# A change to a kernel

A Trainium2 kernel in raw Bass. Each change is traced through the code before it is run; then its result is given, and at the end why.

## The inputs

From the reference program:

~~~python
kernel_name = 'mk_early_fusion_d4_tok_img1024_r4_9e746f'
~~~

The reference program's inputs, by name, type and shape:

~~~text
x: float32 [16, 3, 96, 96]
txt: float32 [16, 77, 256]
L0_tok_W1: float32 [768, 256]
L0_tok_b1: float32 [256]
L0_tok_W2: float32 [256, 256]
L0_tok_b2: float32 [256]
L0_attn_W_dt: float32 [256, 256]
L0_attn_b_dt: float32 [256]
L0_attn_W_B: float32 [16, 256]
L0_attn_W_C: float32 [16, 256]
L0_attn_D_param: float32 [256]
L0_attn_A_log: float32 [256, 16]
L0_attn_gamma: float32 [256]
L0_attn_beta: float32 [256]
L0_ffn_gate_w: float32 [15, 256]
L0_ffn_fc1_w: float32 [15, 512, 256]
L0_ffn_fc1_b: float32 [15, 512]
L0_ffn_geglu_mult: float32 [15, 256]
L0_ffn_fc2_w: float32 [15, 256, 256]
L0_ffn_fc2_b: float32 [15, 256]
L0_ffn_s_fc1_w: float32 [1024, 256]
L0_ffn_s_fc1_b: float32 [1024]
L0_ffn_s_geglu_mult: float32 [512]
L0_ffn_s_fc2_w: float32 [256, 512]
L0_ffn_s_fc2_b: float32 [256]
L1_attn_W_f: float32 [768, 256]
L1_attn_b_f: float32 [768]
L1_attn_W_down: float32 [256, 384]
L1_ffn_W_fc: float32 [1024, 256]
L1_ffn_ln_w: float32 [1024]
L1_ffn_ln_b: float32 [1024]
L1_ffn_W_proj: float32 [256, 1024]
L2_attn_W_theta: float32 [64, 256]
L2_attn_W_phi: float32 [64, 256]
L2_attn_W_g: float32 [256, 256]
L2_ffn_w_gate: float32 [1024, 256]
L2_ffn_w_up: float32 [1024, 256]
L2_ffn_w_down: float32 [256, 1024]
L3_attn_params: float32 [16, 136]
L3_attn_Wv: float32 [256, 256]
L3_attn_bv: float32 [256]
L3_attn_Wo: float32 [256, 256]
L3_attn_bo: float32 [256]
L3_ffn_w_router: float32 [256, 8]
L3_ffn_w1: float32 [8, 256, 1024]
L3_ffn_b1: float32 [8, 1024]
L3_ffn_w2: float32 [8, 1024, 256]
L3_ffn_b2: float32 [8, 256]
~~~

## The kernel

This version passes the check below. Parts that the changes do not touch are left out, as marked.

~~~python
import numpy as np
import concourse.bass as bass
from concourse import mybir
from contextlib import ExitStack
F32 = mybir.dt.float32
F16 = mybir.dt.float16
I32 = mybir.dt.int32
U32 = mybir.dt.uint32
ALU = mybir.AluOpType
ACT = mybir.ActivationFunctionType
AX = mybir.AxisListType
NB = 16
L = 113
LP = 36
D = 256
KC = D // 128
# ... lines 17 to 20 left out
WS = 64.0
# ... lines 22 to 30 left out
    def __init__(self, eng, sem, base=0):
        self.eng, self.sem, self.base, self.n = eng, sem, base, 0
# ... lines 33 to 38 left out
    def __init__(self, nc, name):
        self.nc, self.name, self.ctx, self.sems = nc, name, ExitStack(), []
    def __enter__(self):
        return self
    def sb(self, name, shape, dt=F32):
        return self.ctx.enter_context(self.nc.sbuf_tensor(f"{self.name}_{name}", shape, dt))
    def ps(self, name, shape, dt=F32):
        return self.ctx.enter_context(self.nc.psum_tensor(f"{self.name}_{name}", shape, dt))
    def sem(self, name):
        number = Stage.available.pop(0)
        self.sems.append(self.nc.alloc_semaphore(f"{self.name}_{name}", number))
        return self.sems[-1]
# ... lines 51 to 60 left out
def split_weights(st, core, loads, again=()):
    bufs, sems = [], []
    names, again = [load[0] for load in loads], dict(again)
    for name, dram, hi, lo in loads:
        bufs.append(bufs[names.index(again[name])] if name in again else st.sb(f"{name}_f32", list(dram.shape)))
        sems.append(st.sem(f"{name}_landed"))
    hi_done = st.sem("weights_hi")
    ready = st.sem("weights_split")
    def on_sync(sp):
        for (name, dram, hi, lo), buf, landed in zip(loads, bufs, sems):
# ... lines 71 to 74 left out
        for (name, dram, hi, lo), buf, landed in zip(loads, bufs, sems):
# ... lines 76 to 78 left out
        for n, ((name, dram, hi, lo), buf) in enumerate(zip(loads, bufs)):
# ... lines 80 to 83 left out
    def __init__(self, nc):
        self.nc, self.ctx = nc, ExitStack()
    def sb(self, name, shape, dt=F32):
        return self.ctx.enter_context(self.nc.sbuf_tensor(name, shape, dt, side="right"))
# ... lines 88 to 90 left out
    def __init__(self, st, tag, loads):
        self.loads = loads
        self.buf = [st.sb(f"{tag}_{load[0]}_f32", list(load[1].shape)) for load in loads]
        self.landed = [st.sem(f"{tag}_{load[0]}_landed") for load in loads]
        self.hi_done = st.sem(f"{tag}_hi")
    def load(self, sp):
        for (name, dram, hi, lo), buf, landed in zip(self.loads, self.buf, self.landed):
            sp.dma_start(buf[:], dram).then_inc(landed, 16)
    def high(self, act, n):
        act.wait_ge(self.landed[n], 16)
        act.activation(self.loads[n][2], self.buf[n][:], ACT.Copy, scale=WS).then_inc(self.hi_done, 1)
    def low(self, dve, n):
        dve.wait_ge(self.hi_done, n + 1)
        dve.scalar_tensor_tensor(self.loads[n][3], self.buf[n][:], WS, self.loads[n][2], ALU.mult, ALU.subtract)
class Ternary:
    def __init__(self, st, tag, mats, floor, depth):
        self.mats, self.floor, self.depth, M = mats, floor, depth, len(mats)
        self.buf = [st.sb(f"{tag}_buf{i}", list(mats[0][0].shape)) for i in range(depth)]
# ... lines 109 to 112 left out
        self.landed = [st.sem(f"{tag}_landed{i}") for i in range(M)]
# ... lines 114 to 116 left out
    def load(self, queue, i):
        need(queue, self.made, 2 * (i + 1 - self.depth))
        queue.dma_start(self.buf[i % self.depth][:], self.mats[i][0]).then_inc(self.landed[i], 16)
# ... lines 120 to 130 left out
        dram, out, scale = self.mats[i]
# ... lines 132 to 138 left out
        cols = slice(h * n, (h + 1) * n)
# ... lines 140 to 154 left out
    def __init__(self, early):
        FC = self.FC
        self.s1_hi, self.s1_lo = (early.sb(f"shared_{n}", [128, KC, 2 * FC * 128], F16) for n in ("s1_hi", "s1_lo"))
        self.s2_hi, self.s2_lo = (early.sb(f"shared_{n}", [128, FC, D], F16) for n in ("s2_hi", "s2_lo"))
        self.b1 = early.sb("shared_b1", [128, 2 * FC])
        self.b2_hi, self.b2_lo = early.sb("shared_b2_hi", [1, D], F16), early.sb("shared_b2_lo", [1, D], F16)
class GruWeights:
    EC = 3
    def __init__(self, early):
        EC = self.EC
        self.wf_hi, self.wf_lo = (early.sb(f"gru_{n}", [128, KC, 2 * EC * 128], F16) for n in ("wf_hi", "wf_lo"))
        self.wd_hi, self.wd_lo = (early.sb(f"gru_{n}", [128, EC, D], F16) for n in ("wd_hi", "wd_lo"))
        self.bf, self.nbf = early.sb("gru_bf", [128, 2 * EC]), early.sb("gru_nbf", [128, 2 * EC])
class GeluWeights:
    FC, HF = 8, 1024
    def __init__(self, early):
        self.wq, self.wp = early.sb("bg_wq", [128, KC, self.HF], F16), early.sb("bg_wp", [128, self.FC, D], F16)
        self.scales = early.sb("bg_scales", [128, 2])
        self.lnw, self.lnb = early.sb("bg_lnw", [128, self.FC]), early.sb("bg_lnb", [128, self.FC])
class LinearWeights:
    Z = 64
    def __init__(self, early):
        self.wt_hi, self.wt_lo = (early.sb(f"la_{n}", [128, KC, self.Z], F16) for n in ("wt_hi", "wt_lo"))
        self.wg_hi, self.wg_lo = (early.sb(f"la_{n}", [128, KC, self.Z + D], F16) for n in ("wg_hi", "wg_lo"))
class GluWeights:
    FC, HF = 8, 1024
    def __init__(self, early):
        self.wg, self.wu = (early.sb(f"glu_{n}", [128, KC, self.HF], F16) for n in ("wg", "wu"))
        self.wd = early.sb("glu_wd", [128, self.FC, D], F16)
        self.scales = early.sb("glu_scales", [128, 3])
class AttentionWeights:
    H, HG = 16, 4
    def __init__(self, early):
# ... lines 188 to 196 left out
class PrepareShared:
    def __init__(self, st, d, w, g):
# ... lines 199 to 202 left out
        self.small, self.scaled, self.gained = st.sem("s_small"), st.sem("s_scaled"), st.sem("s_gained")
# ... lines 204 to 261 left out
class PrepareMiddle:
    def __init__(self, st, d, gru, la, mha):
# ... lines 264 to 272 left out
        self.small, self.negated = st.sem("mid_small"), st.sem("mid_negated")
# ... lines 274 to 285 left out
class PrepareLate:
    def __init__(self, st, d, glu, mha):
        self.mha = mha
        self.glu = Ternary(st, "glu", [(d["w_gate"], flat(glu.wg), glu.scales[:, 0:1]),
                                       (d["w_up"], flat(glu.wu), glu.scales[:, 1:2]),
                                       (d["w_dn"], flat(glu.wd), glu.scales[:, 2:3])],
                           lambda dve, out, tot, inv: dve.tensor_scalar(out, tot, inv, 1e-5, ALU.mult, ALU.max), 3)
        self.row, self.heads = st.sb("row", [128, 1], I32), st.sb("heads", [128, mha.H], F16)
        self.numbered, self.masks, self.made = st.sem("numbered"), st.sem("row_masks"), st.sem("spread_made")
# ... lines 295 to 303 left out
        for half in range(8):
# ... lines 305 to 331 left out
    pe.matmul(out, w_hi, x_hi, start=start, stop=False)
    pe.matmul(out, w_hi, x_lo, start=False, stop=False)
# ... lines 334 to 350 left out
def stage_tokens(nc, core, d, m):
    PC = 6
    NP = NB * LP
    HP = NP // 2
    with Stage(nc, "tok") as st:
        pt_hi, pt_lo = st.sb("pt_hi", [128, PC, NP], F16), st.sb("pt_lo", [128, PC, NP], F16)
        w1_hi, w1_lo = st.sb("w1_hi", [128, PC, D], F16), st.sb("w1_lo", [128, PC, D], F16)
        w2_hi, w2_lo = st.sb("w2_hi", [128, KC, D], F16), st.sb("w2_lo", [128, KC, D], F16)
# ... lines 359 to 370 left out
        mw = MoeWeights(st, m, d, 4)
# ... lines 372 to 379 left out
        with nc.Block() as block:
# ... lines 381 to 389 left out
            def _(act):
                w_act(act)
                act.wait_ge(consts, 16)
                for n, (c, s) in enumerate(units):
                    act.wait_ge(hid_ready, n + 1)
                    act.activation(g[:, c, s * HP:(s + 1) * HP], hid[n % 2][:, 0:HP], ACT.Silu, bias=b1[:, c:c + 1],
                                   scale=1.0 / (WS * WS)).then_inc(hid_free, 1)
# ... lines 397 to 473 left out
def stage_features(nc, core, name, src, affine=None, full=None):
    with Stage(nc, name) as st:
        xr = [st.sb(f"xr{u}", [L, GB, D]) for u in range(2)]
        tp = [[st.ps(f"tp{u}{c}", [128, 512]) for c in range(KC)] for u in range(2)]
        normed, tp_ready, hi_done = st.sem("normed"), st.sem("tp_ready"), st.sem("hi_done")
# ... lines 479 to 481 left out
        with nc.Block() as block:
# ... lines 483 to 517 left out
            def _(act):
                for i in range(NG // 2):
                    for u in range(2):
                        for c in range(KC):
                            cols = bass.ds(i * (2 * GT) + u * GT, GT)
                            act.wait_ge(tp_ready, i * 4 + (u * KC + c + 1))
                            if affine is not None:
                                act.activation(core.xt_hi[:, c, cols], tp[u][c][:, 0:GT], ACT.Identity,
                                               bias=affine[1][:, c:c + 1],
                                               scale=affine[0][:, c:c + 1]).then_inc(hi_done, 1)
                            else:
                                act.activation(core.xt_hi[:, c, cols], tp[u][c][:, 0:GT], ACT.Copy).then_inc(hi_done, 1)
def stage_norm_twice(nc, core, d_row):
    with Stage(nc, "twice") as st:
# ... lines 532 to 535 left out
        landed, normed, counted = st.sem("skip_landed"), st.sem("normed"), st.sem("counted")
# ... lines 537 to 575 left out
def need(eng, sem, value):
    if not isinstance(value, int) or value > 0:
        eng.wait_ge(sem, value)
def stage_ssm_inputs(nc, core, d, ssm):
    with Stage(nc, "ssmin") as st:
# ... lines 581 to 584 left out
        row, low = st.sb("row", [128, 1], I32), st.sb("low", [128, 1])
# ... lines 586 to 591 left out
        landed, numbered, masks = st.sem("landed"), st.sem("numbered"), st.sem("masks")
# ... lines 593 to 599 left out
        with nc.Block() as block:
# ... lines 601 to 635 left out
            def _(act):
# ... lines 637 to 643 left out
                for i in range(NG):
                    for c in range(KC):
                        act.wait_ge(pd_ready, i * 2 + (c + 1))
                        act.activation(az[c][:], pd[c][:, 0:GT], ACT.Abs, bias=b_dt[:, c:c + 1],
                                       scale=1.0 / WS).then_inc(pd_abs, 1)
# ... lines 649 to 687 left out
def stage_ssm_scan(nc, core, ssm):
    R = 4
    UN = KC * NS
    with Stage(nc, "scan") as st:
        bx, hs, ch = ([st.sb(f"{n}{r}", [128, GT]) for r in range(R)] for n in ("bx", "hs", "ch"))
        ct, yt = ([st.sb(f"{n}{r}", [128, GT]) for r in range(2)] for n in ("ct", "yt"))
        pb, py = ([st.ps(f"{n}{j}", [128, 512]) for j in range(2)] for n in ("pb", "py"))
# ... lines 695 to 702 left out
        with nc.Block() as block:
# ... lines 704 to 756 left out
            def _(act):
                act.wait_ge(zeroed, KC)
                def copy_out(q):
                    for c in range(KC):
                        act.wait_ge(summed, q * UN + (UN - KC + c + 1))
                        need(act, turned, q * KC)
                        act.activation(yt[c][:], py[c][:, 0:GT], ACT.Copy).then_inc(y_out, 1)
                def body(q, behind):
                    cols = bass.ds(q * GT, GT)
                    for n in range(NS):
                        act.wait_ge(c_ready, q * NS + (n + 1))
                        need(act, weighed, q * UN + KC * (n - 1))
                        act.activation(ct[n % 2][:], pc[:, 0:GT], ACT.Copy).then_inc(c_copied, 1)
                        for c in range(KC):
                            u = n * KC + c
                            need(act, scanned, q * UN + (u + 1 - KC))
                            act.activation(abar[c][:, 0:GT].rearrange("p (b t) -> p b t", t=L)[:, :, 1:L],
                                           ssm.dt[:, c, cols].rearrange("p (b t) -> p b t", t=L)[:, :, 1:L],
                                           ACT.Exp, scale=ssm.a[:, c * NS + n:c * NS + n + 1]).then_inc(decay, 1)
# ... lines 776 to 780 left out
            def _(dve):
                for c in range(KC):
                    dve.memset(abar[c][:, 0:GT].rearrange("p (b t) -> p b t", t=L)[:, :, 0:1], 0.0).then_inc(zeroed, 1)
                def add_y(q, c):
                    dve.wait_ge(turned, q * KC + (c + 1))
                    b = bass.ds(q * GB, GB)
                    half = slice(c * 128, (c + 1) * 128)
# ... lines 788 to 810 left out
class At:
    def __init__(self, i, c, n=4):
        self.i, self.c, self.n, self.j = i, c, n, i * n + c
# ... lines 814 to 817 left out
def steps(eng, n, body):
    for c in range(n % 4):
        body(At(0, c))
    with eng.Fori(0, n // 4) as i:
        for c in range(4):
            body(At(i, n % 4 + c))
PACK = 6
class Moe:
    def __init__(self, name, experts, picks, in_chunks, hid_chunks, gelu, mult, norm):
        self.name, self.E, self.K, self.NF, self.FH = name, experts, picks, in_chunks, hid_chunks
        self.gelu, self.mult, self.norm = gelu, mult, norm
        self.blocks = (picks * T + 127 * experts) // 128
        self.blocks += 1 - self.blocks % 2
        self.words = -(-self.blocks // PACK)
        self.halves = 2 if KC * in_chunks * 128 > 1024 else 1
        self.steps = experts * self.halves
    def buffers(self, nc, ctx, weights):
        def sb(name, shape, dt, ctx=ctx):
            return ctx.enter_context(nc.sbuf_tensor(f"{self.name}_{name}", shape, dt))
# ... lines 837 to 839 left out
        self.ids, self.expert = sb("ids", [128, self.blocks], U32), sb("expert", [1, self.blocks], I32)
        self.packed = sb("packed", [1, self.words], I32)
        self.w1_hi, self.w1_lo = (sb(n, [128, self.E, KC, self.NF * 128], F16, weights) for n in ("w1_hi", "w1_lo"))
        self.w2_hi, self.w2_lo = (sb(n, [128, self.E, self.FH, D], F16, weights) for n in ("w2_hi", "w2_lo"))
        self.rows = nc.dram_tensor(f"{self.name}_rows", [T, D], F32, kind="Internal").ap()
        self.out = nc.dram_tensor(f"{self.name}_out", [self.blocks * 128, D], F32, kind="Internal").ap()
    def first(self, e, k, f):
        at, n = 2 * (k * self.NF + f) * 128, KC * self.NF * 256
        return [w[:].rearrange("p e k n -> p (e k n)").bitcast(mybir.dt.uint8)[:, bass.ds(e * n + at, 256)].bitcast(F16)
                for w in (self.w1_hi, self.w1_lo)]
    def second(self, e, f):
        at, n = 2 * f * D, self.FH * 2 * D
        return [w[:].rearrange("p e f n -> p (e f n)").bitcast(mybir.dt.uint8)[:, bass.ds(e * n + at, 2 * D)].bitcast(F16)
                for w in (self.w2_hi, self.w2_lo)]
class MoeWeights:
    def __init__(self, st, m, d, depth):
        self.m, self.d, self.depth = m, d, depth
        self.n1 = KC * m.NF * 128
        self.buf = [st.sb(f"wbuf{p}", [128, (self.n1 + m.FH * D) // m.halves]) for p in range(depth)]
        self.landed, self.hi_done, self.lo_done = ([st.sem(f"w_{n}{p}") for p in range(depth)]
                                                   for n in ("landed", "hi", "lo"))
# ... lines 861 to 866 stand in the diff
    def parts(self, at, w1, w2):
        m, n1, buf = self.m, self.n1, self.buf[at.of(self.depth)[0]]
        if m.halves == 2:
            half, expert = at.of(2)
            return [((w1, w2)[half][:, bass.ds(expert, 1), :], buf[:], None)]
        e = bass.ds(at.j, 1)
        return [(w1[:, e, :], buf[:, 0:n1], None)] + [
            (w2[:, e, f * D:(f + 1) * D], buf[:, n1 + f * D:n1 + (f + 1) * D],
             self.gain[:, e, f:f + 1].rearrange("p a b -> p (a b)")) for f in range(m.FH)]
    def load_small(self, sp):
        m, d = self.m, self.d
        if m.mult:
            sp.dma_start(self.gain[:].rearrange("p e f -> p (e f)"), d[m.name + "mult"]).then_inc(self.small, 16)
        sp.dma_start(m.b1[:], d[m.name + "b1"]).then_inc(self.small, 16)
        sp.dma_start(self.router[:], d[m.name + "router"]).then_inc(self.small, 16)
    def load(self, sp, at):
        b, uses = at.of(self.depth)
        sp.wait_ge(self.lo_done[b], uses)
        sp.dma_start(self.buf[b][:].rearrange("p (a n) -> p a n", a=1),
                     self.d[self.m.name + "w"][:, bass.ds(at.j, 1), :]).then_inc(self.landed[b], 16)
    def high(self, act, at):
        b, uses = at.of(self.depth)
        act.wait_ge(self.landed[b], uses * 16 + 16)
        for dst, src, g in self.parts(at, self.w1h, self.w2h):
            ins = act.activation(dst, src.rearrange("p (a n) -> p a n", a=1), ACT.Copy if g is None
                                 else ACT.Identity, scale=WS if g is None else g)
        ins.then_inc(self.hi_done[b], 1)
    def scale_small(self, dve):
        m = self.m
        dve.wait_ge(self.small, 48 if m.mult else 32)
        if m.mult:
            dve.tensor_scalar(self.gain[:], self.gain[:], WS, None, ALU.mult).then_inc(self.ready, 1)
            dve.tensor_scalar(m.b1[:, :, 0:m.NF // 2], m.b1[:, :, 0:m.NF // 2], WS, None,
                              ALU.mult).then_inc(self.ready, 1)
        else:
            dve.tensor_scalar(m.b1[:], m.b1[:], WS, None, ALU.mult).then_inc(self.ready, 2)
        dve.tensor_scalar(m.router_hi[:], self.router[:], WS, None, ALU.mult).then_inc(self.ready, 1)
        dve.wait_ge(self.ready, 3)
        dve.scalar_tensor_tensor(m.router_lo[:], self.router[:], WS, m.router_hi[:], ALU.mult,
                                 ALU.subtract).then_inc(self.ready, 1)
        dve.wait_ge(self.ready, 4)
    def low(self, dve, at):
        b, uses = at.of(self.depth)
        dve.wait_ge(self.hi_done[b], uses + 1)
        for (dst, src, g), (hi, _, _) in zip(self.parts(at, self.w1l, self.w2l),
                                             self.parts(at, self.w1h, self.w2h)):
# ... lines 913 to 918 stand in the diff
    with Stage(nc, m.name + "r") as st:
        six = st.sb("six", [L, NB, 6])
        s, dd, var, sd = (st.sb(n, [L, NB]) for n in ("s", "dd", "var", "sd"))
        xr = [st.sb(f"xr{r}", [L, GB, D]) for r in range(XR)]
        parts = [st.sb(f"parts{u}", [L, GB, 2, D], F16) for u in range(2)]
        prob, part = st.sb("prob", [L, NB, E]), st.sb("part", [L, NB, E])
        top, rsum = st.sb("top", [L, NB]), st.sb("rsum", [L, NB])
        vals, idx, idxf = st.sb("vals", [L, NB, 8]), st.sb("idx", [L, NB, 8], U32), st.sb("idxf", [L, NB, 8])
        iota_e, iota_n = st.sb("iota_e", [L, E]), st.sb("iota_n", [L, N])
        iota_p, token = st.sb("iota_p", [L, 128], F16), st.sb("token", [L, NB])
        below = st.sb("below", [L, L], F16)
        hot = [st.sb(f"hot{k}", [L, NB, E]) for k in range(K)]
        many = st.sb("many", [L, NB, E], F16)
        tot, run, keep = st.sb("tot", [L, E, NB]), st.sb("run", [L, E, NB]), st.sb("keep", [L, E, NB])
        cnt_i, nblk = st.sb("cnt_i", [L, E], I32), st.sb("nblk", [L, E])
        bend, base, one_e = st.sb("bend", [L, E]), st.sb("base", [L, E]), st.sb("one_e", [L, E])
        rank, slotf = st.sb("rank", [L, NB, E]), st.sb("slotf", [L, NB, K])
        lane_i, block_i = st.sb("lane_i", [L, NB, K], I32), st.sb("block_i", [L, NB, K], I32)
        lane, blockf = st.sb("lane", [L, NB, K]), st.sb("blockf", [L, NB, K])
        W = m.words
        past, passed = st.sb("past", [L, E]), st.sb("passed", [L, 1])
        owner, place, word = st.sb("owner", [1, W, PACK]), st.sb("place", [1, W, PACK]), st.sb("word", [1, W])
# ... lines 941 to 947 left out
        normed, tp_ready, hi_done, lo_done, row_hi, row_lo = (
            st.sem(n) for n in ("normed", "tp_ready", "hi_done", "lo_done", "row_hi", "row_lo"))
# ... lines 950 to 956 left out
        with nc.Block() as block:
            @block.gpsimd
            def _(pool):
# ... lines 960 to 973 left out
                for c in range(PACK):
                    pool.memset(place[:, :, c:c + 1], 16.0 ** c).then_inc(places, 1)
                for q in range(NG):
                    pool.wait_ge(row_hi, q + 1)
                    pool.tensor_tensor(parts[q % 2][:, :, 1, :], xr[q % XR][:], parts[q % 2][:, :, 0, :],
                                       ALU.subtract).then_inc(row_lo, 1)
# ... lines 980 to 990 left out
            def _(pe):
# ... lines 992 to 1001 left out
                def logits(q):
                    pe.wait_ge(lo_done, (q + 1) * KC)
# ... lines 1004 to 1031 left out
            def _(act):
                def root(half):
                    g = slice(half * HB, (half + 1) * HB)
                    act.wait_ge(var_ready, half + 1)
                    act.activation(sd[:, g], var[:, g], ACT.Sqrt, bias=core.eps[0:L, :],
                                   scale=1.0 / D).then_inc(sd_ready, 1)
                def row_high(q):
                    act.wait_ge(normed, (q + 1) * GB)
                    need(act, stored[q % 2], q // 2 * (16 * len(ROWS)))
                    act.activation(parts[q % 2][:, :, 0, :], xr[q % XR][:], ACT.Copy).then_inc(row_hi, 1)
                def high(q):
                    for c in range(KC):
                        act.wait_ge(tp_ready, q * KC + c + 1)
                        act.activation(core.xt_hi[:, c, q * GT:(q + 1) * GT], tp[q % 2][c][:, 0:GT],
                                       ACT.Copy).then_inc(hi_done, 1)
# ... lines 1047 to 1059 left out
                act.activation(prob[:], part[:], ACT.Exp, scale=1.0 / WS).then_inc(exped, 1)
# ... lines 1061 to 1070 left out
            def _(dve):
# ... lines 1072 to 1097 left out
                def low(q, c):
                    cols = slice(q * GT, (q + 1) * GT)
                    dve.wait_ge(hi_done, q * KC + c + 1)
                    dve.tensor_tensor(core.xt_lo[:, c, cols], tp[q % 2][c][:, 0:GT], core.xt_hi[:, c, cols],
                                      ALU.subtract).then_inc(lo_done, 1)
# ... lines 1103 to 1199 left out
def stage_experts(nc, core, m, d, prepare=None):
    N, NF, FH = m.blocks, m.NF, m.FH
    with Stage(nc, m.name + "x") as st:
# ... lines 1203 to 1213 left out
        py = [st.ps(f"py{p}", [128, 512]) for p in two]
# ... lines 1215 to 1222 left out
        with nc.Block() as block:
# ... lines 1224 to 1249 left out
            def _(pe):
                words = nc.values_load_multi_w_load_instructions(
                    m.packed[0:1, 0:m.words], engines=[mybir.EngineType.PE], min_val=0, max_val=16 ** PACK - 1)[1]
                def expert(n):
# ... lines 1254 to 1300 left out
            def _(act):
# ... lines 1302 to 1316 left out
                def high(n):
# ... lines 1318 to 1350 left out
            def _(dve):
# ... lines 1352 to 1366 left out
                def low(n):
                    p, r = n % 2, n % 3
                    dve.wait_ge(a_ready[p], n // 2 + 1)
                    dve.wait_ge(hi_ready[p], n // 2 + 1)
                    if n >= 3:
                        dve.wait_ge(y_ready[(n - 3) % 2], (n - 3) // 2 + 1)
                    dve.tensor_tensor(a_lo[r][:], act32[p][:], a_hi[r][:], ALU.subtract).then_inc(lo_ready[p], 1)
# ... lines 1374 to 1416 left out
class Combine:
    def __init__(self, st, m):
        self.m = m
        self.got = [[st.sb(f"got{j}{k}", [128, D]) for k in range(m.K)] for j in range(GB)]
        self.gathered = [st.sem(f"gathered{j}") for j in range(GB)]
        self.added, self.picks_added = st.sem("added"), st.sem("picks_added")
# ... lines 1423 to 1465 left out
def stage_shared(nc, core, d, m, w, middle):
    FC = w.FC
    with Stage(nc, "shared") as st:
# ... lines 1469 to 1480 left out
        with nc.Block() as block:
# ... lines 1482 to 1520 left out
            def _(act):
                def high(q, f):
                    n = q * FC + f
                    act.wait_ge(a_ready, n + 1)
                    if f == 0 and q >= 2:
                        act.wait_ge(o_ready[0], (q - 1) * 2)
                        act.wait_ge(o_ready[1], (q - 1) * 2)
                    act.activation(a_hi[q % 2][:, f, :], a32[n % R][:], ACT.Copy).then_inc(hi_ready, 1)
                for q in range(NG):
                    for f in range(FC):
# ... lines 1531 to 1534 left out
                        act.activation(gate[n % R][:], pg[n % R][:, 0:GT], ACT.Gelu, bias=b1[:, FC + f:FC + f + 1],
                                       scale=1.0 / WS).then_inc(gated, 1)
# ... lines 1537 to 1541 left out
            def _(dve):
                def low(q, f):
                    n = q * FC + f
                    dve.wait_ge(hi_ready, n + 1)
                    dve.tensor_tensor(a_lo[q % 2][:, f, :], a32[n % R][:], a_hi[q % 2][:, f, :],
                                      ALU.subtract).then_inc(lo_ready, 1)
                    combine.add(dve, core, q, f)
                def add(q):
                    for j in range(GB):
                        p, b = j % 2, q * GB + j
                        dve.wait_ge(combine.added, b + 1)
                        dve.wait_ge(o_ready[p], q * 2 + (j // 2 + 1))
                        dve.scalar_tensor_tensor(core.h[:, b, :], po[p][:], 1.0 / (WS * WS), core.h[:, b, :],
                                                 ALU.mult, ALU.add).then_inc(o_free[p], 1)
# ... lines 1556 to 1571 left out
def stage_gru(nc, core, d, w, late):
    EC = w.EC
    LS = L + 1
    with Stage(nc, "gru") as st:
# ... lines 1576 to 1588 left out
        N = NG * EC
        unit = lambda n: divmod(n, EC)
        groups = lambda t: t.rearrange("p (b t) -> p b t", t=L)
        with nc.Block() as block:
# ... lines 1593 to 1628 left out
            def _(act):
                act.wait_ge(edges, 4)
                def gates(n):
# ... lines 1632 to 1634 left out
                    act.activation(keep[p][:, :, 1:LS], groups(pk[p][:, 0:GT]), ACT.Sigmoid, bias=nbf[:, e:e + 1],
                                   scale=-1.0 / WS)
                    act.activation(zg[p][:], pk[p][:, 0:GT], ACT.Sigmoid, bias=bf[:, e:e + 1], scale=1.0 / WS)
                    act.wait_ge(x_ready, n + 1)
                    act.activation(sx[p][:], px[p][:, 0:GT], ACT.Sigmoid, bias=bf[:, EC + e:EC + e + 1],
                                   scale=1.0 / WS)
                    act.activation(rx[p][:], px[p][:, 0:GT], ACT.Relu, bias=bf[:, EC + e:EC + e + 1],
                                   scale=1.0 / WS).then_inc(sig_ready, 1)
# ... lines 1643 to 1674 left out
                def add(q, tiles):
                    for j in tiles:
                        p2, b = j % 2, q * GB + j
                        dve.wait_ge(o_ready[p2], q * 2 + (j // 2 + 1))
                        dve.scalar_tensor_tensor(core.h[:, b, :], po[p2][:], 1.0 / WS, core.h[:, b, :],
                                                 ALU.mult, ALU.add).then_inc(o_free[p2], 1)
# ... lines 1681 to 1696 left out
def stage_bit_gelu(nc, core, d, w):
    FC, HF = 8, 1024
    wq, wp, lnw, lnb = w.wq, w.wp, w.lnw, w.lnb
    with Stage(nc, "bgm") as st:
# ... lines 1701 to 1704 left out
        half = st.sb("half", [L, 1])
# ... lines 1706 to 1728 left out
        with nc.Block() as block:
# ... lines 1730 to 1770 left out
            def _(act):
# ... lines 1772 to 1776 left out
                def features(q, u, f):
# ... lines 1778 to 1782 left out
                    act.activation(full[f % 2][:], pt[f % 2][:, 0:GT], ACT.Identity, bias=lnb[:, f:f + 1],
                                   scale=lnw[:, f:f + 1]).then_inc(full_ready, 1)
# ... lines 1785 to 1899 left out
                def add(q, j):
                    p = j % 2
                    dve.wait_ge(o_ready[p], q * 2 + (j // 2 + 1))
                    b = bass.ds(q * GB + j, 1)
                    dve.tensor_tensor(core.h[:, b, :], po[p][:, 0:D].unsqueeze(1), core.h[:, b, :],
                                      ALU.add).then_inc(o_free[p], 1)
# ... lines 1906 to 1921 left out
def stage_bit_glu(nc, core, d, w):
    FC, HF = 8, 1024
    with Stage(nc, "glu") as outer:
# ... lines 1925 to 1927 left out
        with Stage(nc, "gluq") as st:
# ... lines 1929 to 1935 left out
            with nc.Block() as block:
# ... lines 1937 to 1970 left out
                def _(act):
                    for q in range(NG):
                        for c in range(KC):
                            act.wait_ge(t_ready, q * KC + c + 1)
                            act.activation(xq[:, c, q * GT:(q + 1) * GT].rearrange("p (j t) -> p j t", t=L),
                                           pt[q % 2][c][:].rearrange("p (j t) -> p j t", t=128)[:, :, 0:L],
                                           ACT.Copy).then_inc(copied[q % 2], 1)
        with Stage(nc, "glum") as st:
# ... lines 1979 to 1992 left out
            with nc.Block() as block:
# ... lines 1994 to 2036 left out
                def _(act):
                    def gate(at):
                        p = at.of(2)[0]
                        act.activation(dg[p][:].unsqueeze(1), deq[:, bass.ds(at.j, 1), 0:1],
                                       ACT.Copy).then_inc(dg_done, 1)
                        act.wait_ge(dg_done, at.j + 1)
                        for s_ in range(2):
                            act.wait_ge(g_ready, at.j * 2 + (s_ + 1))
                            need(act, gu_done, at.j * 2)
                            act.activation(s[s_][:], pg[s_][:], ACT.Silu, scale=dg[p][:]).then_inc(silu_done, 1)
                    def copy_turned(at):
# ... lines 2048 to 2050 left out
                        act.activation(qt[p][:, :, 0:L], pt[p][:, :, 0:L], ACT.Copy).then_inc(copied[p], 1)
# ... lines 2052 to 2060 left out
                def _(dve):
                    def step(at, behind):
# ... lines 2063 to 2081 left out
                        dve.tensor_scalar(qi[p][:], gu[p][:], MAGIC, 127.0, ALU.subtract, ALU.min).then_inc(quant, 1)
                    def add(at):
                        (p, before), b = at.of(2), bass.ds(at.j, 1)
                        dve.wait_ge(o_ready[p], before + 1)
                        dve.scalar_tensor_tensor(core.h[:, b, :], po[p][:].unsqueeze(1), dq[p][:], core.h[:, b, :],
                                                 ALU.mult, ALU.add).then_inc(o_free[p], 1)
# ... lines 2088 to 2094 left out
def stage_attention(nc, core, d, m, w):
# ... lines 2096 to 2098 left out
    with Stage(nc, "mha") as st:
# ... lines 2100 to 2112 left out
        rec, o = st.sb("rec", [128, KC * L]), st.sb("o", [128, KC * L])
        ot_hi, ot_lo = (st.sb(n, [128, KC * L], F16) for n in ("ot_hi", "ot_lo"))
        pu = st.ps("pu", [128, 512])
        pvo = st.ps("pvo", [L, 2, D])
# ... lines 2117 to 2124 stand in the diff
             "ones_set", "u_ready", "q_ready", "ac_ready", "v_ready", "v_out", "s1_ready", "maxed",
             "peaks_ready", "mt_ready", "qm_ready", "am_ready", "s2_ready", "exped", "pv_done", "rec_ready", "o_made",
             "oh_ready", "ol_ready", "out_ready", "h_added"))
        heads = lambda t: t[:, 0:HG * L].rearrange("p (h t) -> p h t", t=L)
        def turns(eng, prologue, turn):
            prologue()
            for j in range(NB + 1):
                turn(At(0, j, 2), j < NB, j + 1 < NB, j + 2 < NB, j > 0)
        with nc.Block() as block:
# ... lines 2134 to 2140 stand in the diff
                    pool.memset(t[:], 0.0).then_inc(ones_set, 1)
                pool.wait_ge(ones_set, 3)
                pool.memset(unit[:, :, 0:HD], 1.0).then_inc(ones_set, 1)
                with pool.Fori(0, NB) as j:
                    for g in range(4):
                        pool.wait_ge(p_high, j * 4 + (g + 1))
                        pool.tensor_tensor(prob_lo[g][:], prob[g % 2][:], prob_hi[g][:],
                                           ALU.subtract).then_inc(p_low, 1)
            @block.tensor
            def _(pe):
                def project_u(j):
                    need(pe, ac_ready, j)
                    cols = bass.ds(j * L, L)
                    for c in range(H // HG):
                        last = mm3(pe, pu[:, c * L:(c + 1) * L], wl_hi[:, c, :], wl_lo[:, c, :],
                                   core.xt_hi[:, c // 2, cols], core.xt_lo[:, c // 2, cols], True, True)
# ... lines 2157 to 2163 stand in the diff
                            wv_lo[:, k, :], k == 0, False)
                    pe.matmul(pvo[:, 0, :], core.ones16[0:1, 0:L], bv_hi[:], start=False, stop=False)
                    pe.matmul(pvo[:, 0, :], core.ones16[0:1, 0:L], bv_lo[:], start=False,
                              stop=True).then_inc(v_ready, 1)
                def first_pass(j, p, g):
# ... lines 2169 to 2178 left out
                def turn_peaks(j):
                    need(pe, peaks_ready, j + 1)
                    need(pe, am_ready, j)
                    pe.transpose(pt[:], peaks8[:].rearrange("p a h -> p (a h)"),
                                 core.ident[0:L, 0:L]).then_inc(mt_ready, 1)
# ... lines 2184 to 2198 left out
                def weigh_v(j, p, g):
# ... lines 2200 to 2208 left out
                    for n, (v, prob_part) in enumerate(terms):
                        for c in range(HG):
# ... lines 2211 to 2213 left out
                            half = KC + k if v is None else k
# ... lines 2215 to 2217 left out
                def project_out(j):
                    need(pe, ol_ready, j + 1)
                    need(pe, h_added, j)
                    need(pe, v_out, min(j + 2, NB) if isinstance(j, int) else j + 2)
# ... lines 2222 to 2227 left out
                def prologue():
                    project_u(0)
                    project_v(0)
                    project_u(1)
                    for g in (0, 2):
                        first_pass(0, 0, g)
                    turn_peaks(0)
                def turn(at, now, ahead1, ahead2, behind):
# ... lines 2236 to 2261 stand in the diff
                def take_q(j):
                    act.wait_ge(u_ready, j + 1)
                    need(act, ac_ready, j)
                    act.activation(q[:], heads(pu), ACT.Identity, scale=to_q[:]).then_inc(q_ready, 1)
                def take_v(j):
                    act.wait_ge(v_ready, j + 1)
                    need(act, pv_done, j * 4)
                    act.activation(v_hi[:, :, 0:HD], pvo[:, 0, :].rearrange("p (h e) -> p h e", e=HD), ACT.Copy,
                                   scale=1.0 / WS).then_inc(v_high, 1)
                def take_qm(j):
                    act.wait_ge(mt_ready, j + 1)
                    need(act, am_ready, j)
                    act.activation(qm[:], pt[:], ACT.Identity, scale=to_qm[:]).then_inc(qm_ready, 1)
                def exponential(j, g):
                    act.wait_ge(s2_ready, j * 4 + (g + 1))
                    need(act, p_low, j * 4 + (g - 1))
                    act.activation(prob[g % 2][:], heads(s2[g % 2]), ACT.Exp, scale=0.25).then_inc(exped, 1)
                def round_prob(j, g):
                    act.wait_ge(exped, j * 4 + (g + 1))
                    need(act, pv_done, j * 4 + (g - 3))
                    act.activation(prob_hi[g][:], prob[g % 2][:], ACT.Copy).then_inc(p_high, 1)
                def take_o(j):
                    act.wait_ge(o_made, j + 1)
                    need(act, out_ready, j)
                    act.activation(ot_hi[:], o[:], ACT.Copy).then_inc(oh_ready, 1)
                def prologue():
                    for j in range(2):
                        take_q(j)
                    take_qm(0)
                def turn(at, now, ahead1, ahead2, behind):
                    j, p = at.j, at.c % 2
                    if now:
# ... lines 2294 to 2317 stand in the diff
                def split_u(j, p):
                    dve.wait_ge(q_ready, j + 1)
                    need(dve, s2_ready, j * 4 - 4)
                    dve.scalar_tensor_tensor(same[p][:], heads(pu), to_same[:], q[:], ALU.mult, ALU.subtract)
                    dve.scalar_tensor_tensor(cross[p][:], heads(pu), to_cross[:], q[:], ALU.mult,
                                             ALU.add).then_inc(ac_ready, 1)
                def split_v(j):
                    dve.wait_ge(v_high, j + 1)
                    dve.scalar_tensor_tensor(v_lo[:, :, 0:HD], pvo[:, 0, :].rearrange("p (h e) -> p h e", e=HD), 1.0 / WS,
                                             v_hi[:, :, 0:HD], ALU.mult, ALU.subtract).then_inc(v_out, 1)
                def maxima(j, p, g):
                    dve.wait_ge(s1_ready, j * 4 + (g + 1))
                    if g == 0:
                        need(dve, peaks_ready, j - 1)
                    dve.tensor_reduce(out=peak[p][:].rearrange("p (c g) -> p g c", g=HG)[:, g, :], in_=heads(s1[g % 2]), op=ALU.max,
                                      axis=AX.X).then_inc(maxed, 1)
# ... lines 2334 to 2338 left out
                def split_peaks(j, p):
                    dve.wait_ge(qm_ready, j + 1)
                    need(dve, s2_ready, j * 4 - 4)
                    dve.scalar_tensor_tensor(am[p][:], pt[:], low_row[:], qm[:], ALU.mult,
                                             ALU.subtract).then_inc(am_ready, 1)
# ... lines 2344 to 2350 left out
                def split_o(j):
                    dve.wait_ge(oh_ready, j + 1)
                    need(dve, out_ready, j)
                    dve.tensor_tensor(ot_lo[:], o[:], ot_hi[:], ALU.subtract).then_inc(ol_ready, 1)
                def add(j):
                    dve.wait_ge(out_ready, j + 1)
                    b = bass.ds(j, 1)
                    dve.scalar_tensor_tensor(core.h[:, b, :], pvo[:, 1, :].unsqueeze(1), 1.0 / WS, core.h[:, b, :],
                                             ALU.mult, ALU.add).then_inc(h_added, 1)
                def prologue():
                    for j in range(2):
                        split_u(j, j)
                    for g in range(4):
                        maxima(0, 0, g)
                    repeat_peaks(0, 0)
                    split_peaks(0, 0)
                    mw.scale_small(dve)
# ... lines 2368 to 2393 stand in the diff
        ssm = Core()
        sb = lambda n, s, dt=F32: ctx.enter_context(nc.sbuf_tensor(f"ssm_{n}", s, dt))
        ssm.dt, ssm.dx = sb("dt", [128, KC, T]), sb("dx", [128, KC, T])
        ssm.bc, ssm.a = sb("bc", [128, T], F16), sb("a", [128, KC * NS])
# ... lines 2398 to 2410 left out
        core = Core()
        def sb(name, shape, dt=F32):
            return ctx.enter_context(nc.sbuf_tensor(name, shape, dt))
        core.h = sb("h", [L, NB, D])
        core.xt_hi, core.xt_lo = sb("xt_hi", [128, KC, T], F16), sb("xt_lo", [128, KC, T], F16)
        core.ident, core.ident16 = sb("ident", [128, 128]), sb("ident16", [128, 128], F16)
        core.ones16, core.eps = sb("ones16", [128, 128], F16), sb("eps", [128, 1])
        core.mean, core.rstd = sb("mean", [L, NB]), sb("rstd", [L, NB])
        core.gate = nc.alloc_semaphore("gate", Stage.available.pop(0))
# ... lines 2420 to 2456 left out
def stage_load(nc, name, pairs):
    with Stage(nc, name) as st:
        s = st.sem("landed")
# ... lines 2460 to 2465 left out
def kmajor(w):
    K, N = w.shape
# ... lines 2468 to 2472 left out
    rows, cols = np.tril_indices(HD)
# ... lines 2474 to 2479 left out
        for half in range(2):
# ... lines 2481 to 2490 left out
def layout(i):
# ... lines 2492 to 2494 left out
    B, C, H, W = x.shape
# ... lines 2496 to 2541 left out
~~~

## The check

Each version is built for the chip and then run in the instruction-level simulator with its race detector on. The run must end, and the outputs must be finite and agree with the reference within bounds. A version can fail by a data race, a semaphore race, a deadlock, NaN or inf, wrong values, a read of memory that it has not written, or a refusal by the build. The simulator fills memory that was never written with NaN and refuses most reads of bytes that still belong to an earlier tile.

## Change 1, to the kernel above

~~~diff
--- before.py
+++ after.py
@@ -861,6 +861,9 @@
         self.small, self.ready = st.sem("small_landed"), st.sem("mult_ready")
         self.w1h, self.w1l, self.w2h, self.w2l = (w[:].rearrange("p e k n -> p e (k n)")
                                                   for w in (m.w1_hi, m.w1_lo, m.w2_hi, m.w2_lo))
+        self.small_tiles(st)
+    def small_tiles(self, st):
+        m = self.m
         if m.mult:
             self.gain = st.sb("gain", [128, m.E, m.FH])
         self.router = st.sb("router", [128, KC * m.E])
@@ -913,6 +916,37 @@
             ins = dve.scalar_tensor_tensor(dst, src.rearrange("p (a n) -> p a n", a=1),
                                            WS if g is None else g, hi, ALU.mult, ALU.subtract)
         ins.then_inc(self.lo_done[b], 1)
+class CutWeights(MoeWeights):
+    CUTS = 2
+    def __init__(self, st, m, d, depth):
+        self.m, self.d, self.depth = m, d, depth
+        self.cols = KC * m.NF * 128 // self.CUTS
+        self.buf = [st.sb(f"wbuf{p}", [128, self.cols]) for p in range(depth)]
+        self.landed, self.lo_done = ([st.sem(f"w_{n}{p}") for p in range(depth)] for n in ("landed", "lo"))
+        self.hi_done = st.sem("w_hi")
+        self.small, self.ready = st.sem("small_landed"), st.sem("mult_ready")
+        self.w1h, self.w1l, self.w2h, self.w2l = (w[:].rearrange("p e k n -> p e (k n)")
+                                                  for w in (m.w1_hi, m.w1_lo, m.w2_hi, m.w2_lo))
+        self.small_tiles(st)
+        self.pieces = m.E * 2 * self.CUTS
+    def place(self, n, w1, w2):
+        whole, cut = divmod(n, self.CUTS)
+        expert, half = divmod(whole, 2)
+        return (w1, w2)[half][:, expert, cut * self.cols:(cut + 1) * self.cols]
+    def load(self, sp, n):
+        whole, cut = divmod(n, self.CUTS)
+        need(sp, self.lo_done[n % self.depth], n // self.depth)
+        sp.dma_start(self.buf[n % self.depth][:], self.d[self.m.name + "w"][:, whole, cut * self.cols:(cut + 1) * self.cols]
+                     ).then_inc(self.landed[n % self.depth], 16)
+    def high(self, act, n):
+        act.wait_ge(self.landed[n % self.depth], n // self.depth * 16 + 16)
+        act.activation(self.place(n, self.w1h, self.w2h), self.buf[n % self.depth][:], ACT.Copy,
+                       scale=WS).then_inc(self.hi_done, 1)
+    def low(self, eng, n):
+        eng.wait_ge(self.hi_done, n + 1)
+        eng.scalar_tensor_tensor(self.place(n, self.w1l, self.w2l), self.buf[n % self.depth][:], WS,
+                                 self.place(n, self.w1h, self.w2h), ALU.mult,
+                                 ALU.subtract).then_inc(self.lo_done[n % self.depth], 1)
 def stage_route(nc, core, m):
     E, K, N = m.E, m.K, m.blocks
     XR, HB = 3, NB // 2
@@ -2117,8 +2151,8 @@
         s1, s2 = ([st.ps(f"{n}{r}", [L, 512]) for r in two] for n in ("s1", "s2"))
         pacc, pt = st.ps("pacc", [128, 512]), st.ps("pt", [128, L])
         v_high, p_high, p_low = st.sem("v_high"), st.sem("p_high"), st.sem("p_low")
-        mw = MoeWeights(st, m, d, 1)
-        assert m.steps == NB
+        mw = CutWeights(st, m, d, 3)
+        assert mw.pieces == 2 * NB
         (ones_set, u_ready, q_ready, ac_ready, v_ready, v_out, s1_ready, maxed, peaks_ready, mt_ready,
          qm_ready, am_ready, s2_ready, exped, pv_done, rec_ready, o_made, oh_ready, ol_ready, out_ready,
          h_added) = (st.sem(n) for n in (
@@ -2134,7 +2168,8 @@
             @block.sync
             def _(sp):
                 mw.load_small(sp)
-                steps(sp, m.steps, lambda at: mw.load(sp, at))
+                for n in range(mw.pieces):
+                    mw.load(sp, n)
             @block.gpsimd
             def _(pool):
                 for t in (v_hi, v_lo, unit):
@@ -2157,7 +2192,7 @@
                     last.then_inc(u_ready, 1)
                 def project_v(j):
                     need(pe, v_out, j)
-                    need(pe, h_added, j - 1)
+                    need(pe, h_added, j - 2)
                     cols = bass.ds(j * L, L)
                     for k in range(KC):
                         mm3(pe, pvo[:, 0, :], core.xt_hi[:, k, cols], core.xt_lo[:, k, cols], wv_hi[:, k, :],
@@ -2236,26 +2271,25 @@
                     j, p = at.j, at.c % 2
                     if now:
                         second_pass(j, p, 0)
+                    if behind:
+                        weigh_v(j - 1, 1 - p, 2)
+                        weigh_v(j - 1, 1 - p, 3)
                     if ahead1:
                         first_pass(j + 1, 1 - p, 0)
+                    if ahead2:
+                        project_u(j + 2)
                     if now:
                         second_pass(j, p, 2)
+                    if ahead1:
+                        project_v(j + 1)
+                        first_pass(j + 1, 1 - p, 2)
                     if now:
                         weigh_v(j, p, 0)
                         weigh_v(j, p, 1)
+                    if ahead1:
+                        turn_peaks(j + 1)
                     if behind:
                         project_out(j - 1)
-                    if ahead1:
-                        first_pass(j + 1, 1 - p, 2)
-                    if ahead2:
-                        project_u(j + 2)
-                    if ahead1:
-                        project_v(j + 1)
-                    if ahead1:
-                        turn_peaks(j + 1)
-                    if now:
-                        weigh_v(j, p, 2)
-                        weigh_v(j, p, 3)
                 turns(pe, prologue, turn)
             @block.scalar
             def _(act):
@@ -2294,24 +2328,27 @@
                         exponential(j, 0)
                         exponential(j, 1)
                         round_prob(j, 0)
-                        round_prob(j, 1)
-                        if isinstance(j, int) and j == 0:
+                        if j == 0:
                             act.wait_ge(ones_set, 4)
                         take_v(j)
+                        round_prob(j, 1)
+                    if ahead2:
+                        take_q(j + 2)
+                    if now:
+                        exponential(j, 2)
+                        exponential(j, 3)
                     if behind:
                         take_o(j - 1)
                     if now:
-                        exponential(j, 2)
-                        exponential(j, 3)
+                        if j == 0:
+                            act.wait_ge(mw.ready, 2)
+                        mw.high(act, 2 * j)
+                    if ahead1:
+                        take_qm(j + 1)
+                    if now:
                         round_prob(j, 2)
                         round_prob(j, 3)
-                        if isinstance(j, int) and j == 0:
-                            act.wait_ge(mw.ready, 2)
-                        mw.high(act, at)
-                    if ahead2:
-                        take_q(j + 2)
-                    if ahead1:
-                        take_qm(j + 1)
+                        mw.high(act, 2 * j + 1)
                 turns(act, prologue, turn)
             @block.vector
             def _(dve):
@@ -2368,26 +2405,28 @@
                 def turn(at, now, ahead1, ahead2, behind):
                     j, p = at.j, at.c % 2
                     if behind:
+                        mw.low(dve, 2 * j - 1)
+                    if ahead1:
+                        maxima(j + 1, 1 - p, 0)
+                        maxima(j + 1, 1 - p, 1)
+                    if behind:
                         normalize(j - 1)
                     if now:
                         split_v(j)
                     if ahead1:
-                        maxima(j + 1, 1 - p, 0)
-                        maxima(j + 1, 1 - p, 1)
-                    if behind:
-                        split_o(j - 1)
-                    if behind:
-                        add(j - 1)
-                    if ahead1:
                         maxima(j + 1, 1 - p, 2)
                         maxima(j + 1, 1 - p, 3)
                         repeat_peaks(j + 1, 1 - p)
+                    if behind:
+                        split_o(j - 1)
+                    if ahead1:
+                        split_peaks(j + 1, 1 - p)
                     if ahead2:
                         split_u(j + 2, p)
-                    if ahead1:
-                        split_peaks(j + 1, 1 - p)
                     if now:
-                        mw.low(dve, at)
+                        mw.low(dve, 2 * j)
+                    if behind:
+                        add(j - 1)
                 turns(dve, prologue, turn)
 def block_attention0(nc, core, d):
     with ExitStack() as ctx:
~~~

### Trace

1. Hunks in order.
- `MoeWeights.__init__`: the gain and router tiles move into `small_tiles(st)`.
- New `CutWeights`: `depth` buffers of `cols` fp32; per-slot `landed` and `lo_done`; one `hi_done`; half-size pieces.
- Attention builds `CutWeights(st, m, d, 3)` and asserts `mw.pieces == 2 * NB`.
- SP issues 32 loads.
- `project_v` waits `h_added` at `j - 2` instead of `j - 1`; this touches bank `pvo`.
- The PE, ACT and DVE turns are reordered; weights become two pieces per turn.

2. Piece indices. The old assert says m.steps is 16, and `halves` is 2 because the new assert wants E*4 = 32, so E = 8. `place(n)`: n=0 gives expert 0, w1, cut 0; n=1 cut 1; n=2 w2; n=31 expert 7, w2, cut 1. The old two-half `parts` copied one whole buffer into either matrix, so both rows have n1 elements and `cols` = n1/2 covers each row exactly twice. The DRAM index `whole` = n // 2 runs 0..15, matching the old `at.j`. In the scalar_tensor_tensor all operands are 2-D SBUF slices of one width, which is legal.

3. Slots. Load n waits `lo_done[n % 3]` at n // 3. Load 3 waits slot 0 at 1, which is low(0); load 31 waits slot 1 at 10, which is lows 1,4,...,28. `landed` at n//3*16+16 cannot be filled by a later DMA, since that DMA is issued only after the earlier piece's low. ACT issues high 2j and 2j+1; DVE issues low(2j-1) then low(2j), and turn 16 issues low(31). `hi_done` increments on ACT only, in the order DVE waits for them. No piece is lost.

4. Is small data ready? `small_tiles` runs after `small` and `ready` exist. `act.wait_ge(mw.ready, 2)` at j == 0 is met by DVE's prologue `scale_small`. `At(0, j, 2)` gives j = 0*2+j, a Python int, and p = j % 2, so `if j == 0` works.

5. Deadlock, middle turn j.
- PE: second_pass(j,0) needs `am_ready` j+1, from DVE turn j-1. weigh_v(j-1,2) and (j-1,3) need the rounding at the end of ACT turn j-1. first_pass(j+1,0) needs maxima(j,2..3), DVE turn j-1. project_u(j+2) needs `ac_ready` j+2, from split_u(j+1), turn j-1.
- ACT: exponential(j,0..1) follow. take_v(j) needs `pv_done` 4j, just produced. take_q(j+2) needs project_u(j+2), already issued. exponential(j,3) needs `p_low` 4j+2, so round_prob(j,1), which still stands before it.
- DVE: low(2j-1) needs the last high of turn j-1; maxima(j+1,0) needs first_pass(j+1,0); normalize needs `pv_done` 4j; split_v(j) needs take_v(j).
- PE again: project_v(j+1) needs `v_out` j+1, from that split_v, and `h_added` j-1, from add(j-2), at the end of turn j-1. first_pass(j+1,2) needs maxima 0 and 1. turn_peaks(j+1) needs DVE's repeat_peaks. project_out(j-1) needs split_o(j-1), which needs take_o(j-1), which follows exponential(j,3) and PE's second_pass(j,2).
- DVE end: split_peaks(j+1) needs take_qm(j+1), which needs turn_peaks(j+1), not project_out. split_u(j+2) needs `s2_ready` 4j+4. low(2j) needs high(2j), placed before take_qm. add(j-1) needs project_out(j-1). No cycle shows.
- high(2j) needs load 2j, hence low(2j-3), turn j-1; high(2j+1) needs low(2j-2), turn j-1. No cycle.

6. Edges. Turn 0: project_v(1) has `h_added` -1 and the wait is skipped; no `behind`. Turn 16: PE does weigh_v(15,2), (15,3), project_out(15) with `v_out` min(17,16)=16; ACT take_o(15); DVE low(31), normalize(15), split_o(15), add(15). Complete. The `ones_set` wait still precedes take_v(0).

7. `pvo` is 2*256*4 = 2048 bytes, one bank. Does project_v(j+1) write it during a read? The last outstanding add is add(j-2), since project_out(j-1) now comes later in the turn; `h_added` at (j+1)-2 = j-1 is exactly that one. take_v(j) and split_v(j) are covered by `v_out` j+1. Closed.

8. Does project_out(j-1) write while take_v(j+1) reads half 0? project_out waits only `v_out` j+1, not the new V tile. But take_v(j+1) waits `pv_done` 4j+4, incremented by weigh_v(j,3), which stands in PE turn j+1 after project_out(j-1). The Trainium skill's tensor engine page says matmuls complete in program order, so the write is over. The start flag of project_out clears bits, not data, and the V group has ended. Closed.

9. Does add(j-1) on DVE overlap take_v(j+1) on ACT? Both only read, half 1 and half 0 of one bank. Formerly `h_added` j before project_v(j+1) separated them. Now take_v(j+1) needs `pv_done` 4j+4 and `v_ready` j+2; those chains reach split_peaks(j+1) and split_u but not low(2j) or add(j-1). No printed line orders the two reads. The Trainium skill's PSUM page counts even two readers as a hardware collision. No bytes are written, so it is not a memory race in the ordinary sense. On time, add(j-1) needs only low(2j) and project_out(j-1), while take_v(j+1) additionally needs two exponentials, a rounding, second_pass and two weigh_v calls of the next turn. An overlap is possible, though unlikely in time; this remains the open risk.

10. Buffers reused. same/cross[p] are rewritten by split_u(j+2) after `s2_ready` 4j+4. am[1-p] is rewritten after `s2_ready` 4j. v_hi is rewritten after `pv_done` 4j, with weigh_v(j-1,3) now in turn j before it. prob_hi[g] is rewritten after `pv_done` 4j+g-3, exactly weigh_v(j-1,g); Pool's prob_lo[g] follows `p_high`. q and qm are guarded by `ac_ready` and `am_ready`. ot_hi waits `out_ready` j-1. `pacc` holds its group across the turn boundary, while the PE work in between uses s2, pt and pvo; its release wait is in left-out lines, but normalize(j-1) still precedes weigh_v(j,0) without a cycle.

11. Resources. The buffers grow by n1/2 fp32 per partition, and semaphores for weights go from 3 to 7. The free space and `Stage.available` are in left-out lines, so neither total can be formed.

12. Weighing. Counts, slots and the turn order close. The riskiest new access is project_v(j+1) ahead of project_out(j-1) in bank `pvo`, closed by `need(pe, h_added, j - 2)` and take_v's `pv_done` wait. The residual doubt is the unordered pair of reads in step 9, then space. The forecast is a pass.

Verdict before the run: it passes the check (chance of passing: 66 in 100).

### Result

The version failed with a data race.

~~~text
PsumBankConflict: PSUM bank conflict (core 0): Activation READ(mha_pvo) and the earlier DVE READ(mha_pvo) both use PSUM bank 1, partitions 0-31, and nothing orders them: the earlier instruction is DVE instruction #1749 and engine Activation is only synchronized with DVE instructions through #1745.
Prior Instruction I-20064 : DVE TensorScalarPtr wait:S[mha_out_ready]>=1 out=[dt.float32@h_set:[[4096, 113], [1, 256]]] in=[dt.float32@mha_pvo_set+256:[[512, 113], [1, 256]], 0.015625, dt.float32@h_set:[[4096, 113], [1, 256]]] op0=AluOpType.mult reverse0=False op1=AluOpType.add reverse1=False apply_transpose=False is_tensor_scalar_addr=False is_scalar_tensor_tensor=True is_tensor_tensor_scan=False negate_second_output=False  update:S[mha_h_added]++1
Current Instruction I-19442 : ACT Activation wait:S[mha_pv_done]>=8 out=[dt.float16@mha_v_hi_set:[[768, 113], [48, 16], [1, 16]]] in=[dt.float32@mha_pvo_set:[[512, 113], [1, 256]], 0, 0.015625, 0] func=ActivationFunctionType.Copy  update:S[mha_v_high]++1
~~~

## Trying a fix

Step 9 found this pair. `out_ready` >= 1 on the DVE side is `add(0)`, reading `pvo[:, 1, :]`; `pv_done` >= 8 on the ACT side is `take_v(2)`, reading `pvo[:, 0, :]`. `take_v(j)` must wait for `add(j - 2)`, which is `h_added` at `j - 1`.

~~~diff
--- before.py
+++ after.py
@@ -2301,4 +2301,5 @@
                     act.wait_ge(v_ready, j + 1)
                     need(act, pv_done, j * 4)
+                    need(act, h_added, j - 1)
                     act.activation(v_hi[:, :, 0:HD], pvo[:, 0, :].rearrange("p (h e) -> p h e", e=HD), ACT.Copy,
                                    scale=1.0 / WS).then_inc(v_high, 1)
~~~

`take_v(j)` now starts after `add(j - 2)`, and `split_v(j)` already keeps `add(j - 1)` behind it, so ACT and DVE reads of `pvo` are ordered both ways. The new wait is met within turn j-1: `add(j - 2)` needs `project_out(j - 2)` and `low(2j - 2)`, and neither needs ACT turn j. `project_v` keeps its early place. The remaining risk is a left-out wait or a second fault elsewhere in the reordered turns, which the first one hid. Chance of passing: 88 in 100.

The patched version passed the check.

The run confirms that the added wait orders the two reads and brings no deadlock in the simulator; the patched version was not run on a chip. It is a cure: `take_v(j)` waits for `h_added` at `j - 1`, exactly the adds up to `add(j - 2)`, and `split_v(j)` holds `add(j - 1)` back. It also makes the ACT work behind `take_v(j)` wait for `add(j - 2)` and what stands before it on DVE, and it keeps the rest of the change.

## Why change 1 failed

The rule is in the message and in the Trainium skill's PSUM page: two engines on one bank and quadrant at once collide, read against read included. Before the change, `need(pe, h_added, j - 1)` in `project_v(j)` passed the add's completion on through `v_ready`. By that page, overlapping reads on a chip raise error 1004 and mostly return wrong data; whether they overlap there is not run.

The trace in hindsight. Step 9 found the exact pair and the missing order and called it the open risk, but then played it down: "No bytes are written, so it is not a memory race in the ordinary sense", and "unlikely in time". The page that step named counts two readers. Relative timing is not an order.

Step 12 named `project_v(j + 1)` ahead of `project_out(j - 1)` as the riskiest new access and forecast a pass, with the pair of step 9 only a residual doubt. The access it named is closed, and steps 7 and 8 hold for the matmul writes they examine. The riskiest new access was the pair: with `add(j - 1)` moved behind `split_peaks(j + 1)` in the DVE turn, `need(pe, h_added, j - 2)` drops its order, and the `pv_done` wait covers `project_out` but not the add.

Step 9 also wrote, without naming a tile, that the chain reaches `split_u`. For the tile of that DVE turn it does not: `take_v(2)` depends on `second_pass(2, 0)` and so, likely, on `split_peaks(2, 0)`, while `split_u(3, 1)` follows it. The printed waits that need that `split_u` come too late: `project_u(4)` is issued after `weigh_v(1, 3)`, and `take_q(4)` after `take_v(2)`. DVE #1745 is likely that `split_peaks`: two instructions of `split_u`, one of `low(2)` and the add bring the count to #1749.

To carry over. When a wait on a PSUM release is loosened or moved, list every read and write of that bank on each engine, accesses to disjoint columns included, and find a semaphore chain between each cross-engine pair that shares a quadrant. An argument from likely timing closes none of them.
